# A change to a kernel

A Trainium2 kernel in raw Bass. Each change is traced through the code before it is run; then its result is given, and at the end why.

## The inputs

From the reference program:

~~~python
kernel_name = 'mk_gnn_ffn_d2_gnn_r32_28da9c'
~~~

The reference program's inputs, by name, type and shape:

~~~text
x: float32 [256, 512]
src: int32 [4352]
dst: int32 [4352]
edge_attr_128: float32 [4352, 128]
L0_gnn_W: float32 [512, 512]
L0_gnn_b: float32 [512]
L0_gnn_diffusion_weights: float32 [4]
L0_ffn_gw1: float32 [512, 256]
L0_ffn_gb1: float32 [256]
L0_ffn_gw2: float32 [256, 8]
L0_ffn_gb2: float32 [8]
L0_ffn_we1: float32 [8, 512, 1024]
L0_ffn_be1: float32 [8, 1024]
L0_ffn_we2: float32 [8, 1024, 512]
L0_ffn_be2: float32 [8, 512]
L1_gnn_W1: float32 [512, 640]
L1_gnn_b1: float32 [512]
L1_gnn_W2: float32 [512, 512]
L1_gnn_b2: float32 [512]
L1_gnn_W_ih: float32 [1536, 512]
L1_gnn_W_hh: float32 [1536, 512]
L1_gnn_b_ih: float32 [1536]
L1_gnn_b_hh: float32 [1536]
L1_gnn_gamma: float32 [512]
L1_gnn_beta: float32 [512]
L1_gnn_run_mean: float32 [512]
L1_gnn_run_var: float32 [512]
L1_ffn_router_w: float32 [512, 8]
L1_ffn_router_b: float32 [8]
L1_ffn_Wi: float32 [8, 512, 2048]
L1_ffn_Wh: float32 [8, 512, 2048]
L1_ffn_b: float32 [8, 2048]
L1_ffn_Wo: float32 [8, 512, 512]
L1_ffn_bo: float32 [8, 512]
~~~

## The kernel

This version passes the check below. Parts that the changes do not touch are left out, as marked.

~~~python
import numpy as np
import concourse.bass as bass
from concourse import mybir
from contextlib import ExitStack
P = 128
T = 256
NT = T // P
D = 512
KB = D // P
E = 8
LOW = 32
MORE = 2 * T // (P + 1)
EDGES = 4352
ET = EDGES // P
C = 512
EPS = 1e-5
# ... lines 17 to 24 stand in the diff
HOT1 = 5
GATH = 5
# ... lines 27 to 34 left out
    for step in range(E + 1):
# ... lines 36 to 52 left out
def build(nc, A, out, node_rows):
    f32, f32r, bf16, i32, u32 = (mybir.dt.float32, mybir.dt.float32r, mybir.dt.bfloat16,
# ... lines 55 to 57 left out
    AX = mybir.AxisListType.X
    ctx = ExitStack()
    with ctx:
        def sb(name, shape, dt=f32, stack=ctx):
            return stack.enter_context(nc.sbuf_tensor(name, shape, dt))
        def sem(name):
            return ctx.enter_context(nc.semaphore(name))
# ... lines 65 to 68 left out
        xn = sb("xn", [P, NT, D])
        xnT = sb("xnT", [P, NT, KB, P])
        iota_t = sb("iota_t", [P, T])
        node_id = sb("node_id", [P, NT])
        eye2 = sb("eye2", [P, NT, T])
        ident = eye2[:, 0, 0:P]
# ... lines 75 to 82 left out
        minus_half = sb("minus_half", [P, NT])
        iota_b = sb("iota_b", [P, T], bf16)
        more_i = [sb(f"more_i{i}", [P, 1 + MORE], i32) for i in range(2)]
        rw = sb("rw", [P, KB, E])
        gb = sb("gb", [P, 2, E])
# ... lines 88 to 93 stand in the diff
            with ExitStack() as st2:
                g0_src_f = sb("g0_src_f", [P, ET], f32, st2)
# ... lines 96 to 119 left out
        with ExitStack() as st:
            xn_hi = sb("xn_hi", [P, NT, D], f32r, st)
            xn_lo = sb("xn_lo", [P, NT, D], f32r, st)
            xe_hi = sb("xe_hi", [P, KB, 2, P], f32r, st)
            xe_lo = sb("xe_lo", [P, KB, 2, P], f32r, st)
            act3 = sb("act3", [P, 3, C], f32, st)
            hT_hi = sb("hT_hi", [P, 2 * KB, P], f32r, st)
            hT_lo = sb("hT_lo", [P, 2 * KB, P], f32r, st)
            y_hi = sb("y_hi", [P, D], f32r, st)
# ... lines 129 to 135 stand in the diff
            lg = sb("lg", [P, NT, E], f32, st)
            low = sb("low", [P, NT, E + 1], f32, st)
# ... lines 138 to 146 left out
            comb = sb("comb", [P, NT, E], f32, st)
# ... lines 148 to 154 left out
            prod = sb("prod", [P, 2 * NT, E], f32, st)
            ids = sb("ids", [P, 1 + MORE], f32, st)
# ... lines 157 to 163 stand in the diff
            gb1 = sb("gb1", [P, 2], f32, st)
            gw2 = sb("gw2", [P, 2, E], f32, st)
        with ExitStack() as st:
# ... lines 167 to 195 left out
                rz = sb("rz", [P, NT, 3, D], f32, st2)
            edge_space = sb("edge_space", [P, 40 * 256], f32, st)
# ... lines 198 to 205 stand in the diff
            ones = sb("ones", [P, P], f32, st)
        B = [ctx.enter_context(nc.psum_tensor(f"bank{i}", [P, C], f32)) for i in range(8)]
# ... lines 208 to 211 left out
        def quarters(bank):
            return bank[:, :].rearrange("p (k t) -> p k t", k=KB)
        def halves(bank):
            return bank[:, :].rearrange("p (k e t) -> p k e t", k=KB // 2, e=2)
        raw_in = [sem(f"raw_in{i}") for i in range(RAW)]
        hi_cut = sem("hi_cut")
        lo_cut = sem("lo_cut")
        chunk_used = sem("chunk_used")
        layer_done = sem("layer_done")
        x_in, src_in, dst_in, par0, par1, par2, par3 = (sem(n) for n in (
            "x_in", "src_in", "dst_in", "par0", "par1", "par2", "par3"))
        PAR1 = (16 * 9, 16 * 12)
        iota_ok = sem("iota_ok")
        half_ok = sem("half_ok")
        var_ok = sem("var_ok")
        rstd_ok = sem("rstd_ok")
        consts_ok = sem("consts_ok")
        xn_ok = sem("xn_ok")
        xt_ps = sem("xt_ps")
        xt_sb = sem("xt_sb")
        dve_chain = sem("dve_chain")
        pool_chain = sem("pool_chain")
# ... lines 234 to 255 left out
        def both_tiles(eng, n, first_tile, value, chunk):
            if n == 0:
                eng.wait_ge(first_tile, value)
            else:
                eng.wait_ge(chunk_used, chunk + 1)
        class Run:
            def __init__(self, name, layer):
# ... lines 263 to 266 left out
                self.tag = "ffn" if layer == 0 else "lstm"
                self.g_built = sem(f"{name}_g_built")
                self.gather_ps = sem(f"{name}_gather_ps")
                self.turn_ps = sem(f"{name}_turn_ps")
# ... lines 271 to 276 stand in the diff
                self.hT_hi = sem(f"{name}_hT_hi")
                self.hT_lo = sem(f"{name}_hT_lo")
                self.y_cut = sem(f"{name}_y_cut")
                self.sum_ps = sem(f"{name}_sum_ps")
# ... lines 281 to 283 left out
                self.more_in = [sem(f"{name}_more_in{i}") for i in range(RAW)]
                self.more_hi, self.more_lo, self.more_used = (sem(f"{name}_{n}") for n in (
                    "more_hi", "more_lo", "more_used"))
            def chunk(self, kind, e, c):
                if e >= E:
                    return self.end + EC * (e - E) + (c if kind == "in" else self.n_in + c)
                return self.base + self.at[(self.tag, kind, e, c)]
            def used(self, q):
                return (chunk_used, q + 1) if q < self.end else (self.more_used, q - self.end + 1)
# ... lines 293 to 299 stand in the diff
                return self.chunk("out", e, self.n_out - 1)
        ffn, lstm = Run("ffn", 0), Run("lstm", 1)
        gate = {n: sem(f"gate_{n}") for n in (
            "hid_ps", "hid_sb", "lg_ps", "shift", "exp", "d", "dexp", "mask", "pos_ps", "route", "turner", "zero",
            "combT", "more", "xn_cut", "par", "rows")}
        g0 = {n: sem(f"g0_{n}") for n in ("hot", "used", "cnt", "turn_ps", "adj", "h_ps", "xT_hi",
                                          "h", "h_hi", "h_lo", "wh", "u_ps", "ra", "ra_hi", "ra_lo",
                                          "sq_ps", "sq_hi", "sq_lo", "v", "v_hi", "v_lo", "ps")}
        more_chain = [sem("ffn_more_chain"), sem("lstm_more_chain")]
        g1 = {n: sem(f"g1_{n}") for n in (
# ... lines 310 to 312 left out
            "gi_ps", "rz_in", "rz", "n_in", "n", "rows", "gsel", "x_base")}
# ... lines 314 to 319 stand in the diff
        def _(sp):
            sp.dma_start(x[:, :, :], A["x"].rearrange("(n p) d -> p n d", p=P)).then_inc(x_in, 16)
# ... lines 322 to 330 left out
            def more(run):
                sp.wait_ge(gate["more"], run.layer + 1)
# ... lines 333 to 346 left out
            def edge_attr(g):
# ... lines 348 to 351 left out
                sp.dma_start(ea[:, g % 3, 0:n], A["ea"][:, g * GRP * P:g * GRP * P + n]).then_inc(ea_in[g % 3], 16)
# ... lines 353 to 367 left out
        def _(pool):
# ... lines 369 to 372 left out
            pool.dma_start(g0_b[:, :], A["L0_gnn_b"].partition_broadcast(P)).then_inc(par0, 16)
            pool.dma_start(g0_w[:, :], A["L0_gnn_diffusion_weights"].partition_broadcast(P)).then_inc(par0, 16)
            pool.memset(minus_half[:, :], -0.5).then_inc(half_ok, 1)
            pool.wait_ge(half_ok, 1)
            def root(layer):
                pool.wait_ge(var_ok, layer + 1)
                pool.tensor_tensor(rstd[:, :], var_eps[:, :], minus_half[:, :], ALU.pow).then_inc(rstd_ok, 1)
            root(0)
            bn_link = Chain(pool, pool_chain)
# ... lines 382 to 389 left out
            def low_rows(nth):
                n = (2 if nth == 1 else 3) * C
                pool.wait_ge(gate["xn_cut"], 2 * nth)
                pool.tensor_tensor(b_rows[LOW:LOW + E, 0:n], b_raw[LOW:LOW + E, 0:n],
                                   b_rows[LOW:LOW + E, 0:n].bitcast(f32), ALU.subtract).then_inc(gate["rows"], 1)
            pool.iota(sel_v[:, :], [[-1, E]], base=0, channel_multiplier=1,
                      allow_small_or_imprecise_dtypes=True).then_inc(gate["par"], 1)
            for nth, name in enumerate(("L0_ffn_gb2", "L1_ffn_router_b")):
                pool.dma_start(gb[:, nth, :], A[name].partition_broadcast(P)).then_inc(par1, 16)
            pool.dma_start(rw[:, :, :], A["L1_ffn_router_w"].rearrange("(k p) n -> p k n", p=P)).then_inc(par1, 16)
            pool.dma_start(gw1[:, :, :], A["L0_ffn_gw1"].rearrange("(k p) n -> p k n", p=P)).then_inc(par1, 16)
# ... lines 401 to 423 stand in the diff
            pool.memset(gb_rows[:, :].bitcast(f32), 0.0).then_inc(gate["zero"], 1)
            pool.iota(g1_it[:, :, :], [[0, 3], [0, P]], base=0, channel_multiplier=1,
                      allow_small_or_imprecise_dtypes=True).then_inc(gate["par"], 1)
            pool.wait_ge(xn_ok, 3 * NT)
            pool.indirect_dma_start(
                out=mp[:, SUMS - 1, :], out_offset=None, in_=A["x"],
                in_offset=bass.IndirectOffsetOnAxis(ap=src_i[:, 0:1], axis=0)).then_inc(g1["warm"], 16)
            for n in range(NT):
                pool.wait_ge(g1["a_sb"], n + 1)
                pool.dma_start(node_rows[n * P:(n + 1) * P, :], A_sb[:, n, :]).then_inc(g1["a_out"], 16)
            pool.wait_ge(g1["rows"], 2)
            pool.wait_ge(g1["a_out"], 16 * NT)
            for t in range(ET):
                if t >= GATH:
                    pool.wait_ge(g1["mp"], t - GATH + 1)
                pool.indirect_dma_start(
                    out=gath[:, t % GATH, :], out_offset=None, in_=node_rows[:, :],
                    in_offset=bass.IndirectOffsetOnAxis(ap=src_i[:, t:t + 1], axis=0)).then_inc(gath_in[t % GATH], 16)
            for n in range(NT):
# ... lines 443 to 450 stand in the diff
            act.dma_start(dst_i[:, :], A["dst"]).then_inc(dst_in, 16)
# ... lines 452 to 466 left out
            def xT_copy(layer, dst):
                for n in range(NT):
                    act.wait_ge(xt_ps, NT * layer + n + 1)
                    act.activation(dst[:, n, :, :], quarters(B[5 - n]), ACT.Copy).then_inc(xt_sb, 1)
# ... lines 471 to 479 stand in the diff
                def xe_one(e):
                    act.wait_ge(run.gather_ps, e + 1)
                    act.activation(xe_hi[:, :, e % 2, :], quarters(B[6]), ACT.Copy).then_inc(run.xe_hi, 1)
                def outputs(e):
# ... lines 484 to 490 stand in the diff
                        act.activation(hT_hi[:, KB * b:KB * b + KB, :], quarters(B[5 - b]),
                                       ACT.Copy).then_inc(run.hT_hi, 1)
                def results(e):
                    if run.layer == 0:
# ... lines 495 to 498 left out
                    for c, f in ((0, ACT.Sigmoid), (1, ACT.Tanh), (2, ACT.Sigmoid)):
                        act.wait_ge(*run.used(run.chunk("in", e, c)))
                        act.activation(act3[:, c, :], B[2 + c][:, :], f).then_inc(run.gates, 1)
# ... lines 502 to 504 left out
                    act.activation(act3[:, 1, :], act3[:, 0, :], ACT.Tanh).then_inc(run.gates, 1)
                def more_cuts(first, upto):
# ... lines 507 to 513 stand in the diff
                    if step >= 1:
                        turned(step - 1)
                    if step >= 2:
# ... lines 517 to 524 stand in the diff
                        with act.If(number > 0):
                            xe_one(E)
# ... lines 527 to 545 left out
            for n in range(NT):
                act.wait_ge(xt_ps, n + 1)
                act.activation(g0_xT_hi[:, n, :, :], quarters(B[5 - n]), ACT.Copy).then_inc(g0["xT_hi"], 1)
# ... lines 549 to 555 left out
            for n in range(NT):
                act.activation(g0_wh[:, 0, n, :], g0_h[:, n, :], ACT.Copy, scale=g0_w[:, 2:3]).then_inc(g0["wh"], 1)
# ... lines 558 to 565 left out
            for n in range(NT):
                act.activation(g0_wh[:, 1, n, :], g0_h[:, n, :], ACT.Copy, scale=g0_w[:, 0:1]).then_inc(g0["wh"], 1)
            cut_to(4)
            def gating(nth):
                act.wait_ge(xn_ok, NT * (2 * nth - 1) + NT)
                xT_copy(2 * nth - 1, xnT)
                cut_to(SPL if nth == 1 else CHUNK[LSTM_ORDER[0]] + SPL)
                act.activation(xn_hi[:, :, :], xn[:, :, :], ACT.Copy).then_inc(gate["xn_cut"], 1)
# ... lines 574 to 576 left out
                if nth == 1:
# ... lines 578 to 581 left out
                    act.wait_ge(gate["shift"], 1)
# ... lines 583 to 587 left out
            experts(ffn)
            first = CHUNK[("gnn", "W1")]
            cut_to(first + 2)
# ... lines 591 to 597 stand in the diff
            act.wait_ge(gate["zero"], 2)
            act.activation(gb_rows[0:4, :], gb_raw[:, :], ACT.Copy).then_inc(g1["rows"], 1)
# ... lines 600 to 645 left out
        def _(dve):
            link = Chain(dve, dve_chain)
            def cut_lo(n):
                dve.wait_ge(hi_cut, n + 1)
                dve.tensor_tensor(wlo[n % SPL][:, :, :], raw[n % RAW][:, :, :],
                                  whi[n % SPL][:, :, :].bitcast(f32), ALU.subtract).then_inc(lo_cut, 1)
            def more_lo(run, q):
                dve.wait_ge(run.more_hi, q - run.end + 1)
                dve.tensor_tensor(wlo[q % SPL][:, :, :], raw[q % RAW][:, :, :],
                                  whi[q % SPL][:, :, :].bitcast(f32), ALU.subtract).then_inc(run.more_lo, 1)
# ... lines 656 to 703 left out
            for n in range(NT):
                both_tiles(dve, n, g0["h_ps"], 1, 0)
                dve.tensor_tensor(g0_h[:, n, :], B[2 + n][:, :], g0_b[:, :], ALU.add).then_inc(g0["h"], 1)
            dve.wait_ge(g0["turn_ps"], 1)
# ... lines 708 to 711 left out
            for n in range(NT):
                dve.scalar_tensor_tensor(out=g0_adj[:, n, :], in0=g0_sum[:, n, :], scalar=1.0,
                                         in1=eye2[:, n, :], op0=ALU.min, op1=ALU.add).then_inc(g0["adj"], 1)
            for n in range(NT):
                dve.wait_ge(g0["h_hi"], n + 1)
                dve.tensor_tensor(g0_h_lo[:, n, :], g0_h[:, n, :], g0_h_hi[:, n, :].bitcast(f32),
                                  ALU.subtract).then_inc(g0["h_lo"], 1)
# ... lines 719 to 722 left out
            for n in range(NT):
                dve.tensor_scalar(g0_ra[:, n, :], g0_adj[:, n, :].bitcast(f32), g0_rinv[:, n:n + 1], None,
                                  ALU.mult).then_inc(g0["ra"], 1)
# ... lines 726 to 728 left out
            for n in range(NT):
                dve.wait_ge(g0["ra_hi"], n + 1)
                dve.tensor_tensor(g0_ra_lo[:, n, :], g0_ra[:, n, :], g0_ra_hi[:, n, :].bitcast(f32),
                                  ALU.subtract).then_inc(g0["ra_lo"], 1)
            for n in range(NT):
                dve.wait_ge(g0["u_ps"], n + 1)
                dve.wait_ge(g0["wh"], n + 1)
                dve.scalar_tensor_tensor(out=g0_v[:, n, :], in0=B[2 + n][:, :], scalar=g0_rw[:, 0, n:n + 1],
                                         in1=g0_wh[:, 0, n, :], op0=ALU.mult, op1=ALU.add).then_inc(g0["v"], 1)
            for n in range(NT):
                dve.wait_ge(g0["v_hi"], n + 1)
                dve.tensor_tensor(g0_v_lo[:, n, :], g0_v[:, n, :], g0_v_hi[:, n, :].bitcast(f32),
                                  ALU.subtract).then_inc(g0["v_lo"], 1)
            dve.wait_ge(g0["sq_hi"], 1)
            dve.tensor_tensor(g0_sq_lo[:, :, :], squared(), g0_sq_hi[:, :, :].bitcast(f32),
                              ALU.subtract).then_inc(g0["sq_lo"], 1)
# ... lines 745 to 758 left out
            def selectors():
                dve.wait_ge(gate["par"], 1)
                link(dve.tensor_scalar(sel_a[:, :], sel_v[:, :], 0.0, None, ALU.is_equal))
                link(dve.scalar_tensor_tensor(out=sel[:, :], in0=sel_v[:, :], scalar=float(LOW),
                                              in1=sel_a[:, :], op0=ALU.is_equal, op1=ALU.max))
            def gating(nth):
                layernorm(2 * nth - 1)
                if nth == 1:
# ... lines 767 to 776 stand in the diff
                    dve.tensor_tensor(xn_lo[:, :, :], xn[:, :, :], xn_hi[:, :, :].bitcast(f32), ALU.subtract)
                if nth == 1:
# ... lines 779 to 795 left out
                if nth == 1:
                    dve.tensor_tensor(low[:, :, 0:E], lg[:, :, :], top[:, :, 0:1].to_broadcast([P, NT, E]),
                                      ALU.subtract)
                    dve.tensor_tensor(low[:, :, E], top[:, :, 1], top[:, :, 0], ALU.subtract)\
                       .then_inc(gate["shift"], 1)
                else:
                    dve.tensor_tensor(tw[:, :, 0], top[:, :, 1], top[:, :, 0], ALU.subtract).then_inc(gate["d"], 1)
# ... lines 803 to 810 left out
            def expert_weights(nth):
                if nth == 1:
# ... lines 813 to 816 left out
                    dve.tensor_tensor(tw[:, :, 0], tw[:, :, 1], red[:, :], ALU.mult).then_inc(gate["d"], 1)
                dve.wait_ge(gate["dexp"], nth)
                link(dve.tensor_scalar(tw[:, :, 2], tw[:, :, 1], 1.0, None, ALU.add))
                link(dve.reciprocal(tw[:, :, 2], tw[:, :, 2]))
                link(dve.tensor_tensor(tw[:, :, 3], tw[:, :, 1], tw[:, :, 2], ALU.mult))
# ... lines 822 to 830 stand in the diff
                for job in range(MORE):
                    link(dve.scalar_tensor_tensor(out=picked[:, job, :], in0=rank[:, :], scalar=job + 1.0,
                                                  in1=over[:, :], op0=ALU.is_equal, op1=ALU.mult))
# ... lines 834 to 838 left out
            def experts(run):
                more_link = Chain(dve, more_chain[run.layer])
                def cuts(upto):
                    cut_to(min(upto, run.base + len(run.order)))
                def build_g(e):
                    if e >= 4:
                        dve.wait_ge(run.turn_ps, e - 3)
                    for n in range(NT):
                        slot = posm[:, n, e:e + 1] if e < E else more_pc[:, e - E, n:n + 1]
                        ins = dve.tensor_scalar(G[:, (e // 2) % 2, n, e % 2, :],
# ... lines 849 to 857 stand in the diff
                def xe_one(e):
# ... lines 859 to 875 stand in the diff
                    for b in range(run.banks_h):
                        dve.wait_ge(run.hT_hi, run.banks_h * e + b + 1)
                        dve.tensor_tensor(hT_lo[:, KB * b:KB * b + KB, :], quarters(B[5 - b]),
                                          hT_hi[:, KB * b:KB * b + KB, :].bitcast(f32),
                                          ALU.subtract).then_inc(run.hT_lo, 1)
                def results(e):
                    if run.layer == 1:
                        if e + 1 < E:
                            cuts(run.chunk("in", e, 0) + SPL + 1)
                        dve.wait_ge(run.gates, 4 * e + 2)
# ... lines 886 to 889 left out
                        dve.wait_ge(run.gates, 4 * e + 4)
# ... lines 891 to 895 left out
                def prepare(e):
                    job = e - E
                    for n in range(NT):
                        for i, table in enumerate((posm, comb)):
                            ins = dve.tensor_tensor(prod[:, NT * i + n, :], table[:, n, :],
                                                    picked[:, job, :], ALU.mult)
# ... lines 902 to 909 stand in the diff
                    more_link(dve.tensor_scalar(sel_m[:, 1:2], sel_v[:, 0:1], float(LOW), expert,
                                                ALU.subtract, ALU.is_equal))
                    more_link(dve.tensor_tensor(sel_more[:, job:job + 1], sel_m[:, 0:1], sel_m[:, 1:2], ALU.max))
                    build_g(e)
# ... lines 914 to 920 stand in the diff
                build_g(3)
                more_experts(run.layer + 1)
                comb_turned(run.layer + 1)
                number = dve.value_load(more_i[run.layer][0:1, 0:1], min_val=0, max_val=MORE)
                for step in range(E):
                    if step >= 2:
                        outputs(step - 2)
                    if step >= 1:
                        turned(step - 1)
                    if step >= 2:
# ... lines 931 to 938 stand in the diff
                            xe_one(E)
# ... lines 940 to 984 left out
            for n in range(NT):
                dve.tensor_tensor(g1_xT_lo[:, n, :, :], quarters(B[5 - n]),
                                  g1_xT_hi[:, n, :, :].bitcast(f32), ALU.subtract).then_inc(xt_sb, 1)
            cut_to(first + 2)
            dve.wait_ge(gate["par"], 2)
            link(dve.tensor_scalar(galpha[:, :], node_id[0:4, 0:1], 2.0, -1.0, ALU.is_ge, ALU.mult))
            for i, row in ((2, 0.0), (1, 1.0)):
                link(dve.tensor_scalar(g1_t[:, i, :], g1_it[:, i, :], row, None, ALU.is_equal))
# ... lines 993 to 999 stand in the diff
            dve.wait_ge(g1["rows"], 1)
            dve.scalar_tensor_tensor(out=gb_rows[0:4, :], in0=gb_rows[0:4, :].bitcast(f32),
                                     scalar=galpha[:, 0:1], in1=gb_raw[:, :],
                                     op0=ALU.mult, op1=ALU.add).then_inc(g1["rows"], 1)
# ... lines 1004 to 1009 left out
            def ea_cut(g):
                n = min(GRP, ET - g * GRP) * P
                dve.wait_ge(g1["ea_hi"], g + 1)
                dve.tensor_tensor(ea_lo[:, g % 2, 0:n], ea[:, g % 3, 0:n],
                                  ea_hi[:, g % 2, 0:n].bitcast(f32), ALU.subtract).then_inc(g1["ea_lo"], 1)
# ... lines 1015 to 1017 left out
            def m_cut(t):
                dve.wait_ge(g1["m_hi"], t + 1)
                dve.scalar_tensor_tensor(out=m_lo[:, t % MSG, :], in0=mp[:, t % SUMS, :], scalar=0.0,
                                         in1=m_hi[:, t % MSG, :].bitcast(f32), op0=ALU.max,
                                         op1=ALU.subtract).then_inc(g1["m_lo"], 1)
            def hot(t):
                if t >= HOT1:
                    dve.wait_ge(g1["sum_ps"], t - HOT1 + 1)
                dve.tensor_scalar(onehot[:, t % HOT1, :], iota_t[:, :], dst_f[:, t:t + 1], None,
                                  ALU.is_equal).then_inc(g1["hot"], 1)
# ... lines 1028 to 1045 left out
            for b in range(2):
                dve.wait_ge(g1["s1_hi"], b + 1)
                dve.tensor_tensor(s1_lo[:, 2 * b:2 * b + 2, :], two_blocks(B[b]),
                                  s1_hi[:, 2 * b:2 * b + 2, :].bitcast(f32), ALU.subtract).then_inc(g1["s1_lo"], 1)
# ... lines 1050 to 1057 left out
            for b in range(2):
                dve.wait_ge(g1["ag_hi"], b + 1)
                dve.tensor_tensor(ag_lo[:, 2 * b:2 * b + 2, :], agg[:, 2 * b:2 * b + 2, :],
                                  ag_hi[:, 2 * b:2 * b + 2, :].bitcast(f32), ALU.subtract).then_inc(g1["ag_lo"], 1)
# ... lines 1062 to 1092 left out
        def _(pe):
# ... lines 1094 to 1206 left out
            def turn_comb(nth):
                pe.wait_ge(gate["turner"], nth)
# ... lines 1209 to 1214 left out
                    pe.matmul(B[n][:, :], combT[:, n * P:(n + 1) * P], b_out[:, :], start=True, stop=False,
                              skip_group_check=True)
# ... lines 1217 to 1239 stand in the diff
                    for k in range(KB):
                        for n in range(NT):
                            pe.matmul(quarters(B[6])[:, k, :], xn_hi[:, n, k * P:(k + 1) * P],
                                      columns(e, n), start=n == 0, stop=False)
                            ins = pe.matmul(quarters(B[6])[:, k, :], xn_lo[:, n, k * P:(k + 1) * P],
                                            columns(e, n), start=False, stop=n == NT - 1)
                    ins.then_inc(run.gather_ps, 1)
                    turn_g(e)
# ... lines 1248 to 1260 stand in the diff
                    for c in range(run.n_in):
                        if e >= 1 and c == 0:
# ... lines 1263 to 1268 left out
                        if e == 0 and c == 0:
                            pe.wait_ge(gate["rows"], run.layer + 1)
# ... lines 1271 to 1273 left out
                def weighted_sum(e):
                    pe.wait_ge(run.y_cut, 2 * e + 2)
                    pe.wait_ge(run.gt_sb, e + 1)
# ... lines 1277 to 1283 left out
                def second_product(e):
                    pe.wait_ge(run.hT_hi, run.banks_h * (e + 1))
                    if e >= 1:
                        pe.wait_ge(run.y_cut, 2 * e)
                    for c in range(run.n_out):
                        q = run.chunk("out", e, c)
                        pe.wait_ge(*run.lo(q))
                        ins = product(B[7][:, :], hT_hi, hT_lo, q, c * KB, (run.hT_lo, run.banks_h * e + c + 1),
                                      c == 0, c == run.n_out - 1)
# ... lines 1293 to 1307 stand in the diff
                        turn_comb(run.layer + 1)
# ... lines 1309 to 1317 stand in the diff
                        pe.wait_ge(gate["more"], run.layer + 1)
                        number = pe.value_load(more_i[run.layer][0:1, 0:1], min_val=0, max_val=MORE)
                        with pe.If(number > 0):
                            gather_one(E)
                    if step >= 1:
# ... lines 1323 to 1330 stand in the diff
                def before(followed):
                    if followed:
                        first_product(E)
                    weighted_sum(E - 1)
# ... lines 1335 to 1341 stand in the diff
                        first_product(e + 1)
# ... lines 1343 to 1445 left out
def kernel(**inputs):
# ... lines 1447 to 1491 left out
    node_rows = nc.dram_tensor("node_rows", (T, D), _mybir.dt.float32).ap()
# ... lines 1493 to 1495 left out
~~~

## The check

Each version is built for the chip and then run in the instruction-level simulator with its race detector on. The run must end, and the outputs must be finite and agree with the reference within bounds. A version can fail by a data race, a semaphore race, a deadlock, NaN or inf, wrong values, a read of memory that it has not written, or a refusal by the build. The simulator fills memory that was never written with NaN and refuses most reads of bytes that still belong to an earlier tile.

## Change 1, to the kernel above

~~~diff
--- before.py
+++ after.py
@@ -17,8 +17,9 @@
 RAW = 4
 SPL = 4
 WJ = E + MORE
-TURN = P + 2 * WJ
+TURN = 2 + 2 * WJ
 HOT0 = 16
+SLOTS = 32
 HOTS = (5, 7, 19, ET)
 GRP = 4
 NG = -(-ET // GRP)
@@ -88,6 +89,7 @@
         sel_v = sb("sel_v", [P, E])
         sel_a = sb("sel_a", [P, E])
         sel = sb("sel", [P, E], f32r)
+        bn_c = sb("bn_c", [P, 4, D // P])
         with ExitStack() as st:
             g0_b = sb("g0_b", [P, D], f32, st)
             g0_w = sb("g0_w", [P, 4], f32, st)
@@ -129,7 +131,10 @@
             y_lo = sb("y_lo", [P, D], f32r, st)
             G = sb("G", [P, 2, NT, 2, P], f32r, st)
             GT = sb("GT", [P, 3, T], f32r, st)
-            wslot = sb("wslot", [P, 3], f32, st)
+            wslot = sb("wslot", [P, WJ], f32, st)
+            tid = sb("tid", [P, WJ], f32, st)
+            idx = sb("idx", [P, E], i32, st)
+            xg = sb("xg", [P, 2, D], f32, st)
             turner = sb("turner", [P, NT, TURN], f32r, st)
             b_rows = sb("b_rows", [P, 3 * C], f32r, st)
             hid = sb("hid", [P, 2, T], f32, st)
@@ -157,7 +162,7 @@
             more_pc = sb("more_pc", [P, MORE, 2 * NT], f32, st)
             sel_m = sb("sel_m", [P, 2], f32, st)
             sel_more = sb("sel_more", [P, MORE], f32r, st)
-            spare = sb("spare", [P, 3600], f32, st)
+            spare = sb("spare", [P, 2500], f32, st)
             b_raw = sb("b_raw", [P, 3 * C], f32, st)
             b_out = sb("b_out", [E, D], f32, st)
             gw1 = sb("gw1", [P, KB, 256], f32, st)
@@ -198,8 +203,6 @@
             w1e = sb("w1e", [P, D], f32, st)
             g2s = sb("g2s", [P, D], f32, st)
             g2b = sb("g2b", [P, D], f32, st)
-            g2m = sb("g2m", [P, D], f32, st)
-            g2v = sb("g2v", [P, D], f32, st)
             b1 = sb("b1", [P, D], f32, st)
             b2c = sb("b2c", [P, KB], f32, st)
             deg_row = sb("deg_row", [P, T], f32, st)
@@ -271,6 +274,7 @@
                 self.xe_hi = sem(f"{name}_xe_hi")
                 self.xe_lo = sem(f"{name}_xe_lo")
                 self.gt_sb = sem(f"{name}_gt_sb")
+                self.slots = sem(f"{name}_slots")
                 self.gates = sem(f"{name}_gates")
                 self.h_ok = sem(f"{name}_h_ok")
                 self.hT_ps = sem(f"{name}_hT_ps")
@@ -293,7 +297,7 @@
             def lo(self, q):
                 return (lo_cut, q + 1) if q < self.end else (self.more_lo, q - self.end + 1)
             def gathers(self, e):
-                return 2 * (e // 2 + 1) if e < E else e + 1
+                return max(2, e + 1)
             def last_in(self, e):
                 return self.chunk("in", e, self.n_in - 1)
             def last_out(self, e):
@@ -314,6 +318,9 @@
         ea_in = [sem(f"g1_ea_in{i}") for i in range(3)]
         gath_in = [sem(f"g1_gath_in{i}") for i in range(GATH)]
         out_done = sem("out_done")
+        bn_in, bn_out = sem("bn_in"), sem("bn_out")
+        idx_ok, rows_out = sem("idx_ok"), sem("rows_out")
+        xg_in = [sem(f"xg_in{i}") for i in range(2)]
         block = ctx.enter_context(nc.Block())
         weights = A["weights"]
         @block.sync
@@ -401,23 +408,46 @@
             pool.dma_start(gb1[:, :], A["L0_ffn_gb1"]).then_inc(par1, 16)
             pool.dma_start(gw2[:, :, :], A["L0_ffn_gw2"].rearrange("(k p) n -> p k n", p=P)).then_inc(par1, 16)
             moe_params(A["L0_ffn_be1"], A["L0_ffn_be2"])
-            for dst, name in ((g2v, "run_var"), (b1, "b1"), (g2s, "gamma"),
-                              (g2b, "beta"), (g2m, "run_mean")):
-                pool.dma_start(dst[:, :], A["L1_gnn_" + name].partition_broadcast(P)).then_inc(par2, 16)
+            for i, name in enumerate(("run_var", "gamma", "run_mean", "beta")):
+                pool.dma_start(bn_c[:, i, :], A["L1_gnn_" + name].rearrange("(p k) -> p k", p=P)).then_inc(bn_in, 16)
+            pool.dma_start(b1[:, :], A["L1_gnn_b1"].partition_broadcast(P)).then_inc(par2, 16)
             pool.dma_start(w1e[:, :], A["w1e"]).then_inc(par2, 16)
             pool.dma_start(b2c[:, :], A["L1_gnn_b2"].rearrange("(k p) -> p k", p=P),
                            allow_slow_non_contiguous=True).then_inc(par2, 16)
             pool.memset(ones[:, :], 1.0).then_inc(g1["ones"], 1)
-            pool.wait_ge(par2, 16 * 7)
+            pool.wait_ge(bn_in, 16 * 4)
+            var, scale, mean, shift = (bn_c[:, i, :] for i in range(4))
+            bn_link(pool.tensor_scalar(var, var, EPS, None, ALU.add))
+            bn_link(pool.tensor_tensor(var, var, minus_half[:, 0:1].to_broadcast([P, D // P]), ALU.pow))
+            bn_link(pool.tensor_tensor(scale, scale, var, ALU.mult))
+            bn_link(pool.tensor_tensor(mean, mean, scale, ALU.mult))
+            bn_link(pool.tensor_tensor(shift, shift, mean, ALU.subtract))
+            for row, value in enumerate((scale, shift)):
+                pool.dma_start(node_rows[row, :].rearrange("(p k) -> p k", p=P), value).then_inc(bn_out, 16)
+            pool.wait_ge(bn_out, 32)
+            for row, tile in enumerate((g2s, g2b)):
+                pool.dma_start(tile[:, :], node_rows[row, :].partition_broadcast(P)).then_inc(par2, 16)
+            pool.wait_ge(par2, 16 * 5)
+            def keep_rows(run):
+                for n in range(NT):
+                    pool.wait_ge(xn_ok, NT * (2 * run.layer + 1) + n + 1)
+                    pool.dma_start(node_rows[n * P:(n + 1) * P, :], xn[:, n, :]).then_inc(rows_out, 16)
+            def gathers(run):
+                pool.wait_ge(rows_out, 16 * NT * (run.layer + 1))
+                for e in range(2, E):
+                    pool.wait_ge(idx_ok, (E - 2) * run.layer + e - 1)
+                    if e >= 4:
+                        pool.wait_ge(run.gather_ps, run.gathers(e - 2))
+                    pool.indirect_dma_start(
+                        out=xg[:, e % 2, :], out_offset=None, in_=node_rows[:, :],
+                        in_offset=bass.IndirectOffsetOnAxis(ap=idx[:, e:e + 1], axis=0))\
+                        .then_inc(xg_in[e % 2], 16)
             root(1)
+            keep_rows(ffn)
             pool.wait_ge(layer_done, 1)
             low_rows(1)
             pool.wait_ge(gate["rows"], 1)
-            bn_link(pool.tensor_scalar(g2v[:, :], g2v[:, :], EPS, None, ALU.add))
-            bn_link(pool.tensor_tensor(g2v[:, :], g2v[:, :], minus_half[:, 0:1].to_broadcast([P, D]), ALU.pow))
-            bn_link(pool.tensor_tensor(g2s[:, :], g2s[:, :], g2v[:, :], ALU.mult))
-            bn_link(pool.tensor_tensor(g2m[:, :], g2m[:, :], g2s[:, :], ALU.mult))
-            bn_link(pool.tensor_tensor(g2b[:, :], g2b[:, :], g2m[:, :], ALU.subtract))
+            gathers(ffn)
             root(2)
             for r in range(4):
                 pool.dma_start(gb_raw[r:r + 1, :], A["L1_gnn_b_ih" if r % 2 == 0 else "L1_gnn_b_hh"]).then_inc(par3, 16)
@@ -443,8 +473,10 @@
                 bn_link(pool.tensor_tensor(x[:, n, :], x[:, n, :], g2b[:, :], ALU.add))
                 pool.tensor_tensor(x[:, n, :], x[:, n, :], xn[:, n, :], ALU.add).then_inc(g1["x_base"], 1)
             root(3)
+            keep_rows(lstm)
             moe_params(A["lstm_b"], A["L1_ffn_bo"])
             low_rows(2)
+            gathers(lstm)
         @block.scalar
         def _(act):
             act.dma_start(src_i[:, :], A["src"]).then_inc(src_in, 16)
@@ -471,9 +503,9 @@
             def experts(run):
                 def cuts(upto):
                     cut_to(min(upto, run.base + len(run.order)))
-                def xe_two(e):
+                def xe_two():
                     for half in range(2):
-                        act.wait_ge(run.gather_ps, e + half + 1)
+                        act.wait_ge(run.gather_ps, half + 1)
                         ks = slice(half * KB // 2, (half + 1) * KB // 2)
                         act.activation(xe_hi[:, ks, :, :], halves(B[4 if half else 6]),
                                        ACT.Copy).then_inc(run.xe_hi, 1)
@@ -484,7 +516,7 @@
                     act.wait_ge(*run.used(run.last_out(e)))
                     act.wait_ge(run.gt_sb, e + 1)
                     act.activation(y_hi[:, :], B[7][:, :], ACT.Copy,
-                                   scale=wslot[:, e % 3:e % 3 + 1]).then_inc(run.y_cut, 1)
+                                   scale=wslot[:, e:e + 1]).then_inc(run.y_cut, 1)
                 def turned(e):
                     for b in range(run.banks_h):
                         act.wait_ge(run.hT_ps, run.banks_h * e + b + 1)
@@ -507,7 +539,7 @@
                     for q in range(max(first, run.end), upto):
                         more_hi(run, q)
                 cuts(run.base + SPL)
-                xe_two(0)
+                xe_two()
                 for step in range(E):
                     if step >= 2:
                         outputs(step - 2)
@@ -517,8 +549,8 @@
                         cuts(run.last_out(step - 2) + SPL + 1)
                     results(step)
                     if step + 1 < E:
-                        if step % 2:
-                            xe_two(step + 1)
+                        if step >= 1:
+                            xe_one(step + 1)
                     else:
                         act.wait_ge(gate["more"], run.layer + 1)
                         number = act.value_load(more_i[run.layer][0:1, 0:1], min_val=0, max_val=MORE)
@@ -591,7 +623,7 @@
             for n in range(NT):
                 act.wait_ge(xt_ps, 2 * NT + n + 1)
                 act.activation(g1_xT_hi[:, n, :, :], quarters(B[5 - n]), ACT.Copy).then_inc(xt_sb, 1)
-            act.wait_ge(par2, 16 * 7)
+            act.wait_ge(par2, 16 * 5)
             act.activation(w1e_hi[:, :], w1e[:, :], ACT.Copy).then_inc(g1["w1e_hi"], 1)
             cut_to(first + 3)
             act.wait_ge(par3, 16 * 4)
@@ -767,10 +799,9 @@
                     selectors()
                 dve.tensor_scalar(tri[:, 0:P], iota_t[:, 0:P], node_id[:, 0:1], None, ALU.is_gt)
                 dve.memset(tri[:, P:T], 1.0)
-                for n in range(NT):
-                    dve.tensor_copy(turner[:, n, 0:P], ident)
-                dve.tensor_scalar(turner[:, :, P:TURN], iota_t[:, 0:2 * WJ].unsqueeze(1).to_broadcast([P, NT, 2 * WJ]),
-                                  0.0, None, ALU.mult)
+                link(dve.tensor_scalar(turner[:, :, :], iota_t[:, 0:TURN].unsqueeze(1).to_broadcast([P, NT, TURN]),
+                                       0.0, None, ALU.mult))
+                dve.tensor_scalar(turner[:, :, 0], node_id[:, :], 1.0, None, ALU.add)
                 cut_to(SPL if nth == 1 else CHUNK[LSTM_ORDER[0]] + 3)
                 def low_tokens():
                     dve.wait_ge(gate["xn_cut"], 2 * nth - 1)
@@ -822,9 +853,9 @@
                 link(dve.tensor_tensor(oh[:, :, :, :], oh[:, :, :, :],
                                        tw[:, :, 2:4].unsqueeze(3).to_broadcast([P, NT, 2, E]), ALU.mult))
                 link(dve.tensor_tensor(comb[:, :, :], oh[:, :, 0, :], oh[:, :, 1, :], ALU.add))
-                link(dve.tensor_copy(turner[:, :, P:P + E], comb[:, :, :]))
-                dve.tensor_tensor(turner[:, :, P + WJ:P + WJ + E], comb[:, :, :],
-                                  turner[:, :, P:P + E].bitcast(f32), ALU.subtract).then_inc(gate["turner"], 1)
+                link(dve.tensor_copy(turner[:, :, 2:2 + E], comb[:, :, :]))
+                dve.tensor_tensor(turner[:, :, 2 + WJ:2 + WJ + E], comb[:, :, :],
+                                  turner[:, :, 2:2 + E].bitcast(f32), ALU.subtract).then_inc(gate["turner"], 1)
             def more_experts(nth):
                 dve.wait_ge(gate["route"], nth)
                 link(dve.tensor_tensor_scan(rank[:, :], tri[:, P:P + E], over[:, :], 0.0, ALU.mult, ALU.add))
@@ -849,9 +880,9 @@
                                                 iota_t[:, 0:P] if e < E else iota_t[:, P:T],
                                                 slot, None, ALU.is_equal)
                     ins.then_inc(run.g_built, 1)
-                def xe_two(e):
+                def xe_two():
                     for half in range(2):
-                        dve.wait_ge(run.xe_hi, e + half + 1)
+                        dve.wait_ge(run.xe_hi, half + 1)
                         ks = slice(half * KB // 2, (half + 1) * KB // 2)
                         dve.tensor_tensor(xe_lo[:, ks, :, :], halves(B[4 if half else 6]),
                                           xe_hi[:, ks, :, :].bitcast(f32), ALU.subtract).then_inc(run.xe_lo, 1)
@@ -859,17 +890,26 @@
                     dve.wait_ge(run.xe_hi, e + 1)
                     dve.tensor_tensor(xe_lo[:, :, e % 2, :], quarters(B[6]), xe_hi[:, :, e % 2, :].bitcast(f32),
                                       ALU.subtract).then_inc(run.xe_lo, 1)
-                    turned_g(e)
+                    if e >= E:
+                        slots(e)
+                        turned_g(e)
+                def slots(e):
+                    dve.wait_ge(run.turn_ps, e + 1)
+                    at = SLOTS * (e % 2)
+                    if 2 <= e < E:
+                        dve.tensor_scalar(idx[:, e:e + 1], B[5][:, at:at + 1], -1.0, 0.0, ALU.add, ALU.max)\
+                           .then_inc(idx_ok, 1)
+                    dve.tensor_copy(tid[:, e:e + 1], B[5][:, at:at + 1])
+                    dve.tensor_reduce(wslot[:, e:e + 1], B[5][:, at + 2 + e:at + TURN:WJ], AX, ALU.add)\
+                       .then_inc(run.slots, 1)
                 def turned_g(e):
-                    dve.wait_ge(run.turn_ps, e + 1)
-                    turned = B[5][:, 0:NT * TURN].rearrange("p (n c) -> p n c", n=NT)
-                    dve.tensor_copy(GT[:, e % 3, :].rearrange("p (n t) -> p n t", n=NT), turned[:, :, 0:P])
-                    dve.tensor_reduce(wslot[:, e % 3:e % 3 + 1], turned[:, :, P + e:TURN:WJ],
-                                      mybir.AxisListType.XY, ALU.add).then_inc(run.gt_sb, 1)
+                    dve.wait_ge(run.slots, e + 1)
+                    dve.tensor_scalar(GT[:, e % 3, :], iota_t[:, :], tid[:, e:e + 1], -1.0,
+                                      ALU.subtract, ALU.is_equal).then_inc(run.gt_sb, 1)
                 def outputs(e):
                     dve.wait_ge(run.y_cut, 2 * e + 1)
                     dve.wait_ge(run.gt_sb, e + 1)
-                    dve.scalar_tensor_tensor(out=y_lo[:, :], in0=B[7][:, :], scalar=wslot[:, e % 3:e % 3 + 1],
+                    dve.scalar_tensor_tensor(out=y_lo[:, :], in0=B[7][:, :], scalar=wslot[:, e:e + 1],
                                              in1=y_hi[:, :].bitcast(f32), op0=ALU.mult,
                                              op1=ALU.subtract).then_inc(run.y_cut, 1)
                 def turned(e):
@@ -902,8 +942,8 @@
                     more_link(ins)
                     more_link(dve.tensor_reduce(more_pc[:, job, :], prod[:, :, :], AX, ALU.add))
                     weight = more_pc[:, job, NT:2 * NT]
-                    more_link(dve.tensor_copy(turner[:, :, P + e], weight))
-                    dve.tensor_tensor(turner[:, :, P + WJ + e], weight, turner[:, :, P + e].bitcast(f32),
+                    more_link(dve.tensor_copy(turner[:, :, 2 + e], weight))
+                    dve.tensor_tensor(turner[:, :, 2 + WJ + e], weight, turner[:, :, 2 + e].bitcast(f32),
                                       ALU.subtract)
                     expert = ids[:, 1 + job:2 + job]
                     dve.tensor_scalar(sel_m[:, 0:1], sel_v[:, 0:1], expert, None, ALU.is_equal)
@@ -914,7 +954,9 @@
                 build_g(0)
                 build_g(1)
                 expert_weights(run.layer + 1)
-                xe_two(0)
+                xe_two()
+                slots(0)
+                slots(1)
                 turned_g(0)
                 cuts(run.base + SPL)
                 build_g(2)
@@ -931,8 +973,10 @@
                         cuts(run.last_out(step - 2) + SPL + 1)
                     results(step)
                     if step + 1 < E:
-                        if step % 2:
-                            xe_two(step + 1)
+                        if step >= 1:
+                            xe_one(step + 1)
+                        if step + 2 < E:
+                            slots(step + 2)
                         turned_g(step + 1)
                     else:
                         with dve.If(number > 0):
@@ -993,7 +1037,7 @@
                 link(dve.scalar_tensor_tensor(out=gsel[:, i, :], in0=g1_it[:, i, :], scalar=row + 2.0,
                                               in1=g1_t[:, i, :], op0=ALU.is_equal, op1=ALU.max))
             dve.tensor_scalar(gsel[:, 0, :], g1_it[:, 0, :], 0.0, None, ALU.is_ge).then_inc(g1["gsel"], 1)
-            dve.wait_ge(par2, 16 * 7)
+            dve.wait_ge(par2, 16 * 5)
             for n in range(NT):
                 both_tiles(dve, n, g1["a_ps"], 1, CHUNK[("gnn", "W1")])
                 dve.tensor_tensor(A_sb[:, n, :], B[2 + n][:, :], b1[:, :], ALU.add).then_inc(g1["a_sb"], 1)
@@ -1217,23 +1261,23 @@
             def experts(run):
                 def columns(e, n):
                     return G[:, (e // 2) % 2, n, e % 2, :]
-                def gather_two(e):
-                    pe.wait_ge(run.g_built, e + 2)
-                    if e >= 2:
-                        pe.wait_ge(run.xe_lo, run.gathers(e - 1))
-                        if run.layer == 0:
-                            pe.wait_ge(run.hT_lo, run.banks_h * (e - 1))
-                        else:
-                            pe.wait_ge(run.gates, 4 * (e - 1) + 3)
+                def gather_two():
+                    pe.wait_ge(run.g_built, 2)
                     for k in range(KB):
                         ps = halves(B[6 if k < KB // 2 else 4])[:, k % (KB // 2), :, :]
                         for n in range(NT):
-                            both = G[:, (e // 2) % 2, n, :, :]
+                            both = G[:, 0, n, :, :]
                             pe.matmul(ps, xn_hi[:, n, k * P:(k + 1) * P], both, start=n == 0, stop=False)
                             ins = pe.matmul(ps, xn_lo[:, n, k * P:(k + 1) * P], both,
                                             start=False, stop=n == NT - 1)
                         if k % (KB // 2) == KB // 2 - 1:
                             ins.then_inc(run.gather_ps, 1)
+                def turn_rows(e):
+                    pe.wait_ge(xg_in[e % 2], 16 * ((E // 2 - 1) * run.layer + e // 2))
+                    pe.wait_ge(run.xe_lo, run.gathers(e - 1))
+                    for k in range(KB):
+                        ins = pe.transpose(quarters(B[6])[:, k, :], xg[:, e % 2, k * P:(k + 1) * P], ident)
+                    ins.then_inc(run.gather_ps, 1)
                 def gather_one(e):
                     pe.wait_ge(run.g_built, e + 1)
                     pe.wait_ge(run.xe_lo, run.gathers(e - 1))
@@ -1248,13 +1292,15 @@
                 def turn_g(e):
                     if e == 0:
                         pe.wait_ge(gate["turner"], run.layer + 1)
-                    if e >= 1:
-                        pe.wait_ge(run.gt_sb, e)
+                    pe.wait_ge(run.g_built, e + 1)
                     if e >= 2:
-                        pe.wait_ge(run.hT_lo, run.banks_h * (e - 1))
+                        pe.wait_ge(run.slots, e - 1)
+                    if e >= 3:
+                        pe.wait_ge(run.hT_lo, run.banks_h * (e - 2 if e < E else e - 1))
+                    at = SLOTS * (e % 2)
                     for n in range(NT):
-                        ins = pe.matmul(B[5][:, n * TURN:(n + 1) * TURN], columns(e, n),
-                                        turner[:, n, :], start=True, stop=True)
+                        ins = pe.matmul(B[5][:, at:at + TURN], columns(e, n), turner[:, n, :],
+                                        start=n == 0, stop=n == NT - 1)
                     ins.then_inc(run.turn_ps, 1)
                 def first_product(e):
                     pe.wait_ge(run.xe_hi, run.gathers(e))
@@ -1293,15 +1339,16 @@
                         ins.then_inc(run.used(q)[0], 1)
                 def turn_h(e, gathered):
                     pe.wait_ge(run.h_ok, 2 * (e + 1))
-                    pe.wait_ge(run.gt_sb, gathered)
+                    pe.wait_ge(run.slots, gathered)
                     for b in range(run.banks_h):
                         for k in range(KB):
                             h = act3[:, b if run.layer == 0 else 2, k * P:(k + 1) * P]
                             ins = pe.transpose(quarters(B[5 - b])[:, k, :], h, ident)
                         ins.then_inc(run.hT_ps, 1)
                 keep_busy(B[0], 2)
-                gather_two(0)
+                gather_two()
                 turn_g(0)
+                turn_g(1)
                 for step in range(E):
                     first_product(step)
                     if step == 0:
@@ -1309,9 +1356,10 @@
                     if step >= 2:
                         weighted_sum(step - 2)
                     if step + 1 < E:
-                        if step % 2:
-                            gather_two(step + 1)
-                        turn_g(step + 1)
+                        if step >= 1:
+                            turn_rows(step + 1)
+                        if step + 2 < E:
+                            turn_g(step + 2)
                         if step == 0:
                             biases(run.layer + 1)
                     else:
@@ -1323,8 +1371,8 @@
                         second_product(step - 1)
                     if step == E - 1:
                         with pe.If(number > 0):
-                            pe.wait_ge(run.gt_sb, E + 1)
-                    turn_h(step, min(step + 2, E))
+                            pe.wait_ge(run.slots, E + 1)
+                    turn_h(step, min(step + 3, E))
                 keep_busy(B[2], 5 if run.layer else 2)
                 weighted_sum(E - 2)
                 second_product(E - 1)
@@ -1335,7 +1383,7 @@
                 def job(e, followed):
                     if followed:
                         gather_one(e + 1)
-                        pe.wait_ge(run.gt_sb, e + 2)
+                        pe.wait_ge(run.slots, e + 2)
                     turn_h(e, e + 1)
                     second_product(e)
                     if followed:
~~~

### Trace

1. The diff, hunk by hunk.
- Constants: MORE = 512 // 129 = 3, so WJ = 11 and TURN goes from 150 to 24. SLOTS = 32 is new.
- SBUF: `bn_c` [P,4,4] is outside the stacks. `wslot` and `tid` are [P,11], `idx` is [P,8] i32, and `xg` is [P,2,512]. `turner` shrinks, `spare` goes from 3600 to 2500, and `g2m` and `g2v` are gone.
- Semaphores: `slots` per run, `bn_in`, `bn_out`, `idx_ok`, `rows_out`, and `xg_in` twice. `gathers(e)` becomes max(2, e + 1).
- Pool: batch-norm constants are folded in `bn_c` and go through `node_rows` into `g2s` and `g2b`. `keep_rows` stores `xn`, and `gathers` fetches rows for experts 2 to 7.
- ACT and DVE: `xe_two` runs once, then `xe_one` runs per expert. `slots` reads bank 5, and `GT` is computed from `tid`. `par2` waits become 16 * 5.
- PE: `turn_rows` replaces later pair gathers. `turn_g` runs two experts ahead at column 0 or 32 of bank 5, and `turn_h` waits on `slots`.

2. `par2` and the constants. Increments are `b1`, `w1e`, `b2c`, `g2s` and `g2b`: five, so 80 is the full count. `bn_in` reaches 64 from four DMAs, and `bn_out` reaches 32 from two. The reads of `node_rows` follow `pool.wait_ge(bn_out, 32)`, a full DMA count as the Trainium skill's DMA page demands. The fold `(p k)` is the same on load and store. The arithmetic is the removed chain in the same order. The body of `Chain` is left out. Closed by `pool.wait_ge(par2, 16 * 5)` before `keep_rows(ffn)` overwrites rows 0 and 1.

3. `keep_rows`. Layer 0 waits for `xn_ok` 3 and 4; layer 1 waits for 7 and 8. ACT's gating waits for 4 and 8, so these are the right normalisations. `rows_out` is awaited at 32 and 64, both complete counts. Is `node_rows` reused too early by `A_sb`? Those stores wait for `g1["a_sb"]`, which follows PE work after `turn_rows(7)`, which waited for the last gather. Layer 1's store follows the edge aggregation in the same manner. No overlap found.

4. The selector product. `turner` column 0 is `node_id` + 1, column 1 is 0, columns 2..12 hold the weight's high part and 13..23 the low part. The clearing write is linked before column 0 is written. A filled slot gives token + 1, an empty one gives 0. The slice `at + 2 + e:at + TURN:WJ` gives columns 2 and 13 for e = 0, and 12 and 23 for e = 10. `idx` is max(tid − 1, 0), always in 0..255. In `GT`, t − (token + 1) == −1 only at t = token, and an empty slot never matches. Values up to 256 keep their integer form through a small one-hot product. The empty slots fetch row 0 but carry weight 0.

5. Gather counts. `idx_ok` is awaited at 1..6, then 7..12. For e = 4 the pool waits for `gather_ps` ≥ `gathers(2)` = 3, which `turn_rows(2)` supplies after the initial 2. For e = 7 it waits for 6, from `turn_rows(5)`. `xg_in[0]` is awaited at 16, 32, 48 for e = 2, 4, 6, then 64..96 in the second run. Two DMAs in flight on one semaphore? The next gather on a parity waits for the transpose that had awaited the previous one. Closed.

6. `xe` buffers. ACT's `xe_one(2)` waits for `gather_ps` 3, from `turn_rows(2)`, issued after `first_product(1)` and thus after `first_product(0)` read parity 0. MATMULs complete in program order by the TensorE page. `turn_rows(e)` waits for `xe_lo` ≥ max(2, e), so bank 6 has been read: 2 for e = 2, 7 for e = 7. Bank 4 is no longer used for later gathers, so the dropped `gates` and `hT_lo` waits have no access left to guard.

7. `GT` has three slots. Since `turn_g` now runs earlier, can `turned_g(3)` overwrite slot 0 before `weighted_sum(0)`? At DVE step 2 it follows `xe_one(3)`, which needs `turn_rows(3)`, issued at PE step 2 after `weighted_sum(0)`. The last trip, e = 8, follows `gather_one(8)`, after `weighted_sum(5)`. Ordered. `turned_g` also waits for `slots` e + 1, whose increment is on the reduce behind the `tid` copy on the same in-order engine.

8. Bank 5, steady part. At PE step 3, `turn_g(5)` waits for `slots` ≥ 4 and `hT_lo` ≥ 3 × banks_h, so the transposes of expert 2 have been read; `turn_h(2)` had already waited for `slots` 5. Then `turn_h(3, 6)` waits until `slots(5)` is done. At step 7 it waits for 8, and for 9 when `number > 0`. Job e waits for e + 2 when `followed`, otherwise for e + 1 through `turn_h(e, e + 1)`. No bank sharing there.

9. Bank 5 at the start. `turn_g(0)` and `turn_g(1)` are issued together. `slots(0)` waits only for `turn_ps` 1, so it reads columns 0..23 with no order against the write of 32..55. `turn_g(2)` waits for `slots` ≥ 1 and also for `g_built` ≥ 3, which `build_g(2)` raises behind `slots(1)` on DVE, so it does not meet `slots(1)`. For `slots(0)` and `turn_g(1)` the bytes differ but the bank is one, and the PSUM page warns of a collision by bank and quadrant. In time, DVE first does both `xe_two` subtractions, which wait for ACT, while `turn_g(1)` is a few 24-column products right behind `turn_g(0)`. `turn_g(2)` stands behind `first_product(0)`. Of `slots(0)` and `turn_g(1)`: The accesses are far apart, yet no semaphore separates them. `start=True` on the second group clears bits, not data, and the first group is finished by then.

10. Progress. DVE step 0 runs `slots(2)`, fed by `turn_g(2)` at PE step 0 before `turn_h(0)`. The gather of expert s + 1 uses `idx` from DVE step s − 1. PE step 2 needs `g_built` 5, that is `build_g(4)`; its loop call is in omitted lines, so that point stays open. `build_g(4)` itself waits for `turn_ps` 1, which comes early. No cycle shows in printed lines.

11. SBUF layout. Before `spare`, +8 +11 +8 +1024 −252 = +799 words, so `b_raw` moves by 799 − 1100 = −301 words. In the other stack `b1` and its followers move down 1024 words, while `w1e` stays put. The early-loaded parameters need 2436 words from `w1e` to `ones`. Whether they lie in `spare` or past the expert tiles depends on lines 167 to 195, and whether `b_raw` clears the first stack depends on lines 96 to 119. Both are left out, so a clobber is possible but not shown. The total falls in both printed stacks.

12. Weighing. Index, count and reuse checks close. Remaining risks are the bank-5 start in step 9, where bytes are disjoint and times far apart, and the layout in step 11. The riskiest new access is the row gather through `node_rows`, closed by `pool.wait_ge(rows_out, 16 * NT * (run.layer + 1))` and the `xg_in` wait. The forecast is a pass, with a bank conflict as the main alternative.

Verdict before the run: it passes the check (chance of passing: 62 in 100).

### Result

The version failed with a data race.

~~~text
PsumBankConflict: PSUM bank conflict (core 0): DVE READ(bank5) and the earlier PE WRITE(bank5) both use PSUM bank 5, partitions 0-31, and nothing orders them: the earlier instruction is PE instruction #232 and engine DVE is only synchronized with PE instructions through #230.
Prior Instruction I-3663 :  PE Matmult out=[dt.float32@bank5_set+32:[[512, 128], [1, 24]]] in=[dt.float32r@turner_set+24:[[48, 128], [1, 24]], dt.float32r@G_set+384:[[1024, 128], [1, 128]]] start_tensor_calc=False stop_tensor_calc=True tile_size=(128, 128) tile_position=(0, 0)  update:S[ffn_turn_ps]++1
Current Instruction I-2056 : DVE TensorCopy wait:S[ffn_turn_ps]>=1 out=[dt.float32@tid_set:[[11, 128], [1, 1]]] in=[dt.float32@bank5_set:[[512, 128], [1, 1]]] 
~~~

## Trying a fix

Step 9 found it: PE #232 is `turn_g(1)` at column 32, while the `tid` copy of `slots(0)` waits only for `ffn_turn_ps` 1, thus #230. Both accesses need semaphore order by bank.

~~~diff
--- before.py
+++ after.py
@@ -895,5 +895,5 @@
                         turned_g(e)
                 def slots(e):
-                    dve.wait_ge(run.turn_ps, e + 1)
+                    dve.wait_ge(run.turn_ps, max(2, e + 1))
                     at = SLOTS * (e % 2)
                     if 2 <= e < E:
@@ -1295,5 +1295,5 @@
                     pe.wait_ge(run.g_built, e + 1)
                     if e >= 2:
-                        pe.wait_ge(run.slots, e - 1)
+                        pe.wait_ge(run.slots, e)
                     if e >= 3:
                         pe.wait_ge(run.hT_lo, run.banks_h * (e - 2 if e < E else e - 1))
~~~

`slots(0)` now starts after both opening products; `turn_g(2)` starts after both opening reads. From `turn_g(3)` to `turn_g(7)` the new count is already met by the earlier `turn_h`. No cycle appears: `turn_g(1)` needs only `g_built` 2, and `slots(1)` needs nothing from `first_product(0)`. The extra experts wait for a read that precedes them. The main risk is a fault hidden so far, most likely the layout left open in step 11. Chance of passing: 70 in 100.

The patched version passed the check.

The run confirms that the two waits together pass the check; the patched version was not run on a chip. The patch cures the fault: the order is real and needed by bank. It gives up the overlap of `slots(0)` with `turn_g(1)`; the rest of the change stays. No run tested the second hunk alone. The printed waits show no need for it: before the patch `turn_g(2)` already waited for `g_built` ≥ 3, and `build_g(2)`, which raises it, stands behind `slots(1)` on DVE.

## Why change 1 failed

The deciding rule is in the message and on the Trainium skill's PSUM page: engines are kept apart by bank and quadrant, not by address. In the old kernel `turn_g(e)` waited for `gt_sb` ≥ e, so one turn was out at a time.

On a chip nothing separates the accesses either. If they overlapped, the skill's page gives `PSUM_COLLISION` and mostly wrong read data, disjoint columns included. The two `xe_two` subtractions before `slots(0)` make an overlap unlikely in time, but nothing enforces it.

The trace in hindsight. Step 9 found the pair and then dismissed it. It wrote "The accesses are far apart, yet no semaphore separates them", and step 12 kept it only as an alternative because "bytes are disjoint and times far apart". Estimated time was taken as protection. The printed waits sufficed to decide: the fault was certain for a checker of ordering.

Step 8's "No bank sharing there" holds for the steady part that it covers. At step 3, `turn_g(5)` waits for `slots` ≥ 4, which covers experts 0 to 3, and leaves `slots(4)` to the preceding `turn_h(2)`, which waits for 5. The start is different: `turn_g(2)` precedes every `turn_h` of its run, and there `slots(1)` is covered by the wait of `turn_g(2)` for `g_built` ≥ 3, which `build_g(2)` raises behind `slots(1)` on DVE. Step 11's sum of +799 words agrees with the printed shapes, but the step leaves out the 16 words of `bn_c`, which stands ahead of both stacks. By the step's own way of counting, `w1e` does not stay put but moves up 16 words, `b1` moves down 1008 and `b_raw` moves down 285. Its open layout question played no part in either result.

To carry over. When a change puts two results side by side in one PSUM bank and issues the producer ahead, check that any two accesses to that bank × quadrant by different engines are ordered, one way or the other. Disjoint columns and distance in time order nothing.
